# A change to a kernel

A Trainium2 kernel in raw Bass. Each change is traced through the code before it is run; then its result is given, and at the end why.

## The inputs

From the reference program:

~~~python
kernel_name = 'mk_gnn_preln_d4_gnn_r32_5a6da7'
~~~

The reference program's inputs, by name, type and shape:

~~~text
x: float32 [50000, 128]
src: int32 [25000]
dst: int32 [25000]
edge_attr_4: float32 [25000, 4]
L0_gnn_a_i: float32 [128]
L0_gnn_a_j: float32 [128]
L0_gnn_W: float32 [128, 128]
L1_gnn_agg_W: float32 [128, 128]
L1_gnn_agg_b: float32 [128]
L1_gnn_edge_W1: float32 [4, 128]
L1_gnn_edge_b1: float32 [128]
L1_gnn_edge_W2: float32 [128, 1]
L1_gnn_edge_b2: float32 [1]
L1_gnn_upd_W1: float32 [256, 128]
L1_gnn_upd_b1: float32 [128]
L1_gnn_upd_W2: float32 [128, 128]
L1_gnn_upd_b2: float32 [128]
L1_gnn_ln_g: float32 [128]
L1_gnn_ln_b: float32 [128]
L1_gnn_res_W: float32 [128, 128]
L2_gnn_W: float32 [128, 128]
L3_gnn_eps: float32 [1]
L3_gnn_W1: float32 [128, 256]
L3_gnn_b1: float32 [256]
L3_gnn_W2: float32 [256, 128]
L3_gnn_b2: float32 [128]
~~~

## The kernel

This version passes the check below. Parts that the changes do not touch are left out, as marked.

~~~python
from contextlib import ExitStack, contextmanager
import concourse.bass as bass
from concourse import mybir
F32 = mybir.dt.float32
BF16 = mybir.dt.bfloat16
I32 = mybir.dt.int32
ALU = mybir.AluOpType
ACT = mybir.ActivationFunctionType
N = 50000
E = 25000
D = 128
P = 128
ET = -(-E // P)
EP = ET * P
K = 4
EG = ET // K
GC = P * K
PN = P
GN = PN * K
NG = -(-N // GN)
NPAD = NG * GN
# ... lines 22 to 27 stand in the diff
NOWHERE = N + DUMP
LAST = N - (NG - 1) * GN
DW = D + 4
def ds(start, size):
    return bass.ds(start, size)
class Steps:
    def __init__(self, eng, sem, base, passed, between=()):
        self.eng, self.sem, self.value, self.passed, self.between = eng, sem, base, passed, list(between)
    def __call__(self, ins):
        ins.then_inc(self.sem, 1)
        self.value = self.value + 1
        if self.between:
            self.between.pop(0)()
        self.eng.wait_ge(self.sem, self.value)
    def rest(self):
        for emit in self.between:
            emit()
# ... lines 45 to 47 left out
    def __init__(self, t_, name, n, rows=P):
# ... lines 49 to 54 left out
def roots(dve, step, s, last, lo, hi):
    step(last)
    dve.sem_inc(step.passed, 1)
# ... lines 58 to 70 left out
def over(eng, n, unroll, ahead, body):
    loops = (n - ahead) // unroll
    for g in range(unroll):
        body(g, g, 0)
    with eng.Fori(1, loops) as i:
        for b in range(unroll):
            body(unroll * i + b, b, i)
    for g in range(unroll * loops, n):
        body(g, g % unroll, g // unroll)
def wait(eng, s, value):
    if not isinstance(value, int) or value > 0:
        eng.wait_ge(s, value)
def there(g, n):
    return not isinstance(g, int) or 0 <= g < n
def program(nc, a, out):
    with ExitStack() as whole:
        bank = [whole.enter_context(nc.psum_tensor(f"bank{i}", [128, 512], F32)) for i in range(8)]
        def sb(name, shape, dt=F32, ctx=whole):
            return ctx.enter_context(nc.sbuf_tensor(name, shape, dt))
# ... lines 90 to 99 left out
        ident = sb("ident", [128, 128])
        src_t = sb("src_t", [P, ET], I32)
        end_t = sb("end_t", [P, ET], I32)
        where_t = sb("where_t", [P, ET], I32)
        with semaphores(nc, whole) as sem:
            with ExitStack() as ctx:
                esb = lambda name, shape, dt=F32: sb(name, shape, dt, ctx)
                prepare(nc, a, sem, sb, bank, ident, src_t, end_t)
                m_dst = esb("m_dst", [P, ET * D])
                si = esb("si", [P, ET])
                sj = esb("sj", [P, ET])
                alpha = esb("alpha", [P, ET])
                src_p = esb("src_p", [P, ET], I32)
                dst_p = esb("dst_p", [P, ET], I32)
                src_k = esb("src_k", [P, ET], I32)
# ... lines 115 to 122 stand in the diff
        with semaphores(nc, whole) as sem:
            layer1_edges(nc, a, sem, sb, bank, ident, agg0, xs, x1, agg1, wrow, src_t, end_t, gates)
            layer1_nodes(nc, a, sem, sb, bank, ident, x1, agg1, x2)
        with semaphores(nc, whole, last=True) as sem:
            layer2(nc, a, sem, sb, bank, ident, x2, xe, out, src_t, where_t, gates)
            layer3(nc, a, sem, sb, bank, ident, table, xe, share, out, where_t, end_t, gates)
@contextmanager
def semaphores(nc, whole, last=False):
    with ExitStack() as ctx:
        known, kept = {}, {}
        def sem(name, pool=False):
            mine = kept if pool else known
            if name not in mine:
                mine[name] = (whole if pool else ctx).enter_context(nc.semaphore(name))
            return mine[name]
# ... lines 138 to 144 stand in the diff
            @block.sync
            def _(sp):
# ... lines 147 to 159 left out
def prepare(nc, a, sem, sb, bank, ident, src_t, end_t):
    with ExitStack() as ctx:
# ... lines 162 to 168 stand in the diff
                sp.dma_start(nxt_i[:, :], a["nxt_t"]).then_inc(loaded, 16)
                sp.dma_start(src_t[:, :], a["src_t"]).then_inc(loaded, 16)
            @block.gpsimd
            def _(pool):
                pool.memset(ident[:, :], 0.0).then_inc(made, 1)
                pool.wait_ge(made, 1)
                pool.affine_select(out=ident[:, :], in_=ident[:, :], compare_op=ALU.not_equal, fill=1.0,
                                   base=0, pattern=[[-1, 128]], channel_multiplier=1).then_inc(made, 1)
            @block.vector
            def _(dve):
                step = Steps(dve, step_s, 0, None)
                dve.wait_ge(loaded, 48)
                dve.tensor_copy(key[:, :], dst_i[:, :])
# ... lines 182 to 185 left out
def edge_rows(nc, a, sem, sb, bank, ident, agg0, agg1, xs, m_dst, si, sj, src_p, dst_p, src_k, dst_k, ew_t):
    with ExitStack() as ctx:
        t_ = lambda name, shape, dt=F32: sb("a_" + name, shape, dt, ctx)
        zeros = t_("zeros", [PN, FILL * DW])
        R = 4
# ... lines 191 to 193 left out
        ht = [t_(f"ht{b}", [D, GC]) for b in range(2)]
        cur = [t_(f"cur{b}", [P, 2 * K], I32) for b in range(R)]
        ln = [Stats(t_, f"ln{b}", 2 * K) for b in range(2)]
        junk = t_("junk", [P, 2 * K, D])
# ... lines 198 to 209 left out
        made_w, turned, evac, prod, kept = (sem("a_" + s) for s in ("made_w", "turned", "evac", "prod", "kept"))
        stashed = [sem(f"a_stashed{b}") for b in range(R)]
        staged, stats, relued, dots, copied, step_s, hid_mm, hid_done, ew_mm = (
            sem("a_" + s) for s in ("staged", "stats", "relued", "dots", "copied", "step", "hid_mm", "hid_done", "ew_mm"))
# ... lines 214 to 220 stand in the diff
                sp.dma_start(src_p[:, :], a["src"].rearrange("(p t) -> p t", t=ET)).then_inc(consts, 16)
                sp.dma_start(dst_p[:, :], a["dst"].rearrange("(p t) -> p t", t=ET)).then_inc(consts, 16)
                sp.dma_start(src_k[:, :], a["src_k"].rearrange("(p t) -> p t", t=ET)).then_inc(consts, 16)
                sp.dma_start(dst_k[:, :], a["dst_k"].rearrange("(p t) -> p t", t=ET)).then_inc(consts, 16)
                sp.dma_start(ai[:, :], row("L0_gnn_a_i").broadcast_to([P, D])).then_inc(consts, 16)
                sp.dma_start(aj[:, :], row("L0_gnn_a_j").broadcast_to([P, D])).then_inc(consts, 16)
# ... lines 227 to 229 left out
                sp.dma_start(b2[:, :], row("L1_gnn_edge_b2").broadcast_to([P, 1])).then_inc(consts, 16)
                sp.dma_start(w0[:, :], a["L0_gnn_W"]).then_inc(consts, 16)
                sp.wait_ge(zeroed, 1)
                for r in range(0, (N + DUMP - NPAD) // REST, FILL):
                    n = min(FILL, (N + DUMP - NPAD) // REST - r)
                    sp.dma_start(agg0[NPAD + r * REST:NPAD + (r + n) * REST, :].rearrange("(p r) d -> p (r d)", r=n), zeros[0:REST, 0:n * D]).then_inc(filled, 16)
                def stash(j, b, i):
                    sp.wait_ge(gathered[b], 128 * (i + 1))
                    sp.dma_start(xs.rearrange("(p t) d -> p t d", t=ET)[:, ds(j * K, K), :], xg[b][:, K:2 * K, :]).then_inc(stashed[b], 16)
                def supply(j, b, i):
                    wait(sp, hid_mm, j - 1)
                    sp.dma_start(at[b % 2][:, :], a["attr"][:, ds(j * GC, GC)]).then_inc(attr[b % 2], 16)
                    for agg, width in ((agg0, D), (agg1, DW)):
                        sp.dma_start(agg[ds(j * P * FILL, P * FILL), :].rearrange("(p r) d -> p (r d)", r=FILL), zeros[:, 0:FILL * width]).then_inc(filled, 16)
# ... lines 244 to 267 left out
            def _(dve):
                dve.wait_ge(consts, 176)
                def dot(j, c):
                    def one(k, o, h, v):
                        ins = dve.scalar_tensor_tensor(junk[:, o + k, :], h, 1.0, v[:, :], ALU.mult, ALU.mult,
                                                       accum_out=sc[c][:, o + k:o + k + 1])
# ... lines 274 to 290 left out
                def group(j, b, i):
# ... lines 292 to 334 left out
            def _(pe):
                pe.wait_ge(consts, 176)
                def turn(j, b):
# ... lines 338 to 341 left out
                    last.then_inc(turned, 1)
                def times_w(j, b):
                    pe.wait_ge(evac, j + 1)
# ... lines 345 to 347 left out
                    last.then_inc(prod, 1)
# ... lines 349 to 364 left out
                over(pe, EG, 2, 2, weigh)
def softmax(nc, sem, sb, bank, ident, si, sj, dst_p, alpha, earlier, spare, share):
    with ExitStack() as ctx:
        t_ = lambda name, shape: sb("s_" + name, shape, F32, ctx)
        key, e, same, gate, f, f2, bk, w = (t_(n, [P, ET]) for n in ("key", "e", "same", "gate", "f", "f2", "bk", "w"))
        gate_b = t_("gate_b", [P, ET])
        cols = t_("cols", [P, 1])
        row = {n: t_("row_" + n, [1, 128]) for n in
               ("k0", "kl", "cont", "on", "g_on", "g_cont", "onb", "g_onb", "g_contb", "edge", "run", "enter", "rev")}
        step_s, rows_s, cols_s, e1, e2, made, shares, kept = (
# ... lines 375 to 381 stand in the diff
                sp.dma_start(share.rearrange("(p t) -> p t", t=ET), f[:, :]).then_inc(kept, 16)
# ... lines 383 to 395 stand in the diff
                step = Steps(dve, step_s, 0, None)
                def to_row(dst_row, col):
                    step(dve.tensor_copy(cols[:, :], col))
                    dve.sem_inc(rows_s, 1)
# ... lines 400 to 402 left out
                def to_col(src_row):
                    dve.sem_inc(rows_s, 1)
# ... lines 405 to 432 left out
                    step(dve.tensor_tensor_scan(row["run"][0:1, P - 1::-1], row["g_onb"][0:1, P - 1::-1],
                                                row["edge"][0:1, P - 1::-1], -BIG, ALU.add, ALU.max))
# ... lines 435 to 440 left out
                step(dve.tensor_tensor_scan(r["run"], r["g_on"], r["edge"], -BIG, ALU.add, ALU.max))
# ... lines 442 to 446 left out
                dve.tensor_tensor(f[:, :], e[:, :], bk[:, :], ALU.subtract).then_inc(e1, 1)
# ... lines 448 to 451 left out
                    step(dve.tensor_tensor_scan(r["run"], r["on"], r["edge"], 0.0, ALU.mult, ALU.add))
# ... lines 453 to 462 left out
                dve.sem_inc(shares, 1)
# ... lines 464 to 468 left out
            def _(pe):
                for n, kind in enumerate(jobs):
                    pe.wait_ge(rows_s, n + 1)
                    if kind == "row":
                        pe.transpose(bank[0][0:1, 0:P], cols[:, 0:1], ident[0:P, 0:P]).then_inc(cols_s, 1)
                    else:
                        pe.transpose(bank[1][0:P, 0:1], row["enter"][0:1, 0:P], ident[0:1, 0:1]).then_inc(cols_s, 1)
def scatter_by_source(nc, a, sem, sb, bank, ident, agg0, m_dst, alpha, src_p, earlier, spare, ew_t, share, wrow):
# ... lines 477 to 489 stand in the diff
        added = sem("b_added", pool=True)
        HT = ET // 2
        share_r, w_r = t_("share_r", [HT, 2, P]), t_("w_r", [HT, 2, P])
# ... lines 493 to 506 stand in the diff
                sp.wait_ge(weights_out, 16)
            @block.gpsimd
            def _(pool):
                def scatter(j, b, i):
                    pool.wait_ge(indices, j + 1)
# ... lines 512 to 574 stand in the diff
        t_ = lambda name, shape, dt=F32: sb("e_" + name, shape, dt, ctx)
        R, S, B = 6, 3, 4
        ring, two, three = range(R), range(2), range(S)
        w, wa, bias = t_("w", [D, D]), t_("wa", [D, D]), t_("bias", [D, 1])
        from_i = [t_(f"from_i{b}", [P, K], I32) for b in ring]
        to_i = [t_(f"to_i{b}", [P, K], I32) for b in ring]
        keyrow = [t_(f"keyrow{b}", [P, GC + 1], I32) for b in two]
        wb = [t_(f"wb{b}", [P, GC]) for b in two]
        ga, xr = ([t_(f"{n}{b}", [P, K, D]) for b in ring] for n in ("ga", "xr"))
        na, nx = ([t_(f"{n}{b}", [P, 2 * K, D]) for b in ring] for n in ("na", "nx"))
        ln = [Stats(t_, f"ln{b}", K) for b in two]
        h = [t_(f"h{b}", [P, K, D]) for b in two]
        ht, mt, run = ([t_(f"{n}{b}", [D, GC]) for b in two] for n in ("ht", "mt", "run"))
# ... lines 588 to 592 left out
        keys_in, weights_in = ([sem(f"e_{n}{b}") for b in two] for n in ("keys_in", "weights_in"))
        consts, from_set, to_set, gated, gelued, added, step_s, stats, relued, turned, evac, prod, silued, weighed, scanned, back, results = (
            sem("e_" + n) for n in ("consts", "from_set", "to_set", "gated", "gelued", "added", "step", "stats", "relued", "turned", "evac",
                                    "prod", "silued", "weighed", "scanned", "back", "results"))
        marks = sem("e_marks")
        ngelued, nsums = sem("e_ngelued"), sem("e_nsums")
        passed = sem("passed")
        flat = lambda t: t[:, :, :].rearrange("p k d -> p (k d)")
        NR = 2 * GN
# ... lines 602 to 608 stand in the diff
                    sp.dma_start(na[b][:, :, :], rows8(agg0, j)).then_inc(nodes_in[b], 16)
                    if isinstance(j, int) and j == EG - 1:
                        sp.dma_start(nx[b][0:real, :, :], a["x"][j * NR:N, :].rearrange("(p k) d -> p k d", k=2 * K)).then_inc(nodes_in[b], 16)
                    else:
                        sp.dma_start(nx[b][:, :, :], rows8(a["x"], j)).then_inc(nodes_in[b], 16)
                def load_rows(j, b):
                    wait(sp, relued, j - R + 1)
                    sp.dma_start(xr[b][:, :, :], xs[ds(j * GC, GC), :].rearrange("(k p) d -> p k d", p=P)).then_inc(rows_in[b], 16)
                def load_keys(j, b):
                    wait(sp, gated, j - 1)
                    sp.sem_inc(passed, 1)
                    sp.dma_start(keyrow[b % 2][:, :], a["dst_row"][ds(j * GC, GC + 1)].rearrange("(o e) -> o e", o=1)
                                 .broadcast_to([P, GC + 1])).then_inc(keys_in[b % 2], 16)
                    wait(sp, weighed, j - 1)
                    sp.dma_start(wb[b % 2][:, :], wrow[ds(j * GC, GC)].rearrange("(o e) -> o e", o=1)
                                 .broadcast_to([P, GC])).then_inc(weights_in[b % 2], 16)
# ... lines 625 to 627 left out
                def group(j, b, i):
# ... lines 629 to 651 left out
            def _(pool):
# ... lines 653 to 670 left out
                def group(j, b, i):
# ... lines 672 to 689 left out
            def _(dve):
# ... lines 691 to 720 left out
                def scan(j, b):
# ... lines 722 to 725 left out
                    before = run[(b - 1) % 2][:, GC - 1:GC] if there(j - 1, EG) else 0.0
                    dve.tensor_tensor_scan(run[b % 2][:, :], gates[:, ds(j * GC, GC)], mt[b % 2][:, :], before,
                                           ALU.mult, ALU.add).then_inc(scanned, 1)
                def group(j, b, i):
# ... lines 730 to 750 left out
            def _(act):
# ... lines 752 to 764 left out
                def evacuate(j, b):
                    act.wait_ge(turned, j + 1)
                    wait(act, prod, j - 1)
                    act.activation(ht[b % 2][:, :], bank[0][:, 0:GC], ACT.Copy).then_inc(evac, 1)
# ... lines 769 to 777 left out
                def group(j, b, i):
# ... lines 779 to 802 left out
            def _(pe):
# ... lines 804 to 809 left out
                def product(j, b):
                    pe.wait_ge(evac, j + 1)
                    wait(pe, silued, j)
                    pe.matmul(bank[1][:, 0:GC], w[:, :], ht[b % 2][:, :], start=True, stop=True).then_inc(prod, 1)
                def turn_back(j, b):
                    pe.wait_ge(scanned, j + 1)
                    wait(pe, results, j - 1)
                    for k in range(K):
                        last = pe.matmul(bank[2 + b % 2][:, k * D:(k + 1) * D], run[b % 2][:, k * P:(k + 1) * P], wa[:, :], start=True, stop=True)
                    last.then_inc(back, 1)
                def group(j, b, i):
# ... lines 821 to 832 left out
def bias_parts(dve, step, made, row, part, split, ones):
# ... lines 834 to 843 left out
    dve.tensor_copy(split[64:65, :], part[64:65, :]).then_inc(made, 1)
# ... lines 845 to 847 left out
def layer1_nodes(nc, a, sem, sb, bank, ident, x1, agg1, x2):
    with ExitStack() as ctx:
        t_ = lambda name, shape, dt=F32: sb("d_" + name, shape, dt, ctx)
        R, Z, O = 8, 4, 4
        NQ, NR, K2 = NG // 2, 2 * GN, 2 * K
        ring, two = range(R), range(2)
# ... lines 854 to 863 left out
        ht = [t_(f"ht{b}", [D, GN]) for b in range(O)]
        early = [Stats(t_, f"early{b}", K2) for b in range(3)]
        ln = [Stats(t_, f"ln{b}", 2 * K2) for b in two]
        loaded = [sem(f"d_loaded{b}") for b in ring]
        stored = [sem(f"d_stored{b}") for b in range(Z)]
        consts, b2_in, gains_in, made, made_s, first_s, step_s, normed, turned, evac, mm, silued, mo, stats, onormed, scaled, shifted, sums = (
            sem("d_" + s) for s in ("consts", "b2_in", "gains_in", "made", "made_s", "first_s", "step_s", "normed", "turned", "evac",
                                    "mm", "silued", "mo", "stats", "onormed", "scaled", "shifted", "sums"))
        cleared, marked = sem("d_cleared"), sem("d_marked")
        passed = sem("passed")
        flat = lambda ap: ap.rearrange("p k d -> p (k d)")
        half = lambda tile, n: tile[:, n * K:(n + 1) * K, 0:D]
        rows8 = lambda ap, q: ap[ds(q * NR, NR), :].rearrange("(p k) d -> p k d", k=K2)
        def halves(eng, ahead, body):
            def both(q, b, i):
# ... lines 879 to 885 stand in the diff
                    sp.dma_start(x[b][:, :, :], rows8(x1, q)).then_inc(loaded[b], 16)
                    sp.dma_start(ag[b][:, :, :], rows8(agg1, q)).then_inc(loaded[b], 16)
                def move(q, b, i):
                    sp.wait_ge(sums, 2 * (q + 1))
                    sp.sem_inc(passed, 1)
# ... lines 891 to 894 left out
                row = lambda n, to: a[n].rearrange("(o d) -> o d", o=1).broadcast_to([to, D])
# ... lines 896 to 911 left out
            def _(pool):
                def mark(q, b, i):
                    pool.wait_ge(loaded[b], 32 * (i + 1))
                    pool.sem_inc(passed, 1)
                    wait(pool, stored[b % Z], 16 * (2 * i + b // Z))
                    pool.sem_inc(passed, 1)
# ... lines 918 to 923 left out
            def _(dve):
# ... lines 925 to 941 left out
                def group(q, b, i):
# ... lines 943 to 972 left out
            def _(act):
# ... lines 974 to 981 left out
                def evacuate(g, b, n):
                    act.wait_ge(turned, g + 1)
                    wait(act, mo, g - O + 1)
                    act.activation(ht[(2 * b + n) % O][:, :], bank[n][:, 0:GN], ACT.Copy).then_inc(evac, 1)
# ... lines 986 to 1053 left out
class Node3:
# ... lines 1055 to 1059 left out
        self.consts, self.made, self.made_s = sem(nm + "consts"), sem(nm + "made"), sem(nm + "made_s")
    N_CONSTS = 16 * 6
    def load(self, sp, a):
        sp.dma_start(self.eps1[:, :], a["L3_gnn_eps"].rearrange("(o d) -> o d", o=1).broadcast_to([D, 1])).then_inc(self.consts, 16)
        sp.dma_start(self.b2[:, :], a["L3_gnn_b2"].rearrange("(o d) -> o d", o=1).broadcast_to([65, D])).then_inc(self.consts, 16)
# ... lines 1065 to 1069 left out
        step = Steps(dve, self.made_s, 0, None)
# ... lines 1071 to 1085 left out
def layer2(nc, a, sem, sb, bank, ident, x2, xe, out, src_t, where_t, gates):
    with ExitStack() as ctx:
        t_ = lambda name, shape, dt=F32: sb("m_" + name, shape, dt, ctx)
        R, S, B = 6, 3, 4
        two, three = range(2), range(S)
        n3 = Node3(t_, sem, "m_")
        w = t_("w", [D, D])
        pairs = t_("pairs", [P, EG * 2 * K], I32)
        from_i = [t_(f"from_i{b}", [P, 2 * K], I32) for b in range(R)]
        marks, none, src_f = (t_(n, [P, ET]) for n in ("marks", "none", "src_f"))
        xg = [t_(f"xg{b}", [P, 2 * K, DW]) for b in range(R)]
# ... lines 1097 to 1103 stand in the diff
        nt, ut, vt = ([t_(f"{n}{b}", [D, GC]) for b in two] for n in ("nt", "ut", "vt"))
        z = [t_(f"z{b}", [P, 2 * K, D]) for b in three]
# ... lines 1106 to 1114 stand in the diff
        flat = lambda ap: ap.rearrange("p k d -> p (k d)")
        half = lambda tile, n: tile[:, n * K:(n + 1) * K, 0:D]
        NR = 2 * GN
# ... lines 1118 to 1124 stand in the diff
                    sp.dma_start(nx[b][:, :, :], rows8(x2, j)).then_inc(nodes_in[b], 16)
                def keep(j, b):
                    sp.wait_ge(results, j + 1)
                    sp.dma_start(xe[ds(j * GC, GC), :].rearrange("(p k) d -> p k d", k=K), res[b % S][:, :, :]).then_inc(kept[b % S], 16)
                def store(j, b):
                    sp.wait_ge(nsums, 2 * (j + 1))
                    if isinstance(j, int) and j == EG - 1:
                        sp.dma_start(out[j * NR:N, :].rearrange("(p k) d -> p k d", k=2 * K), z[b % S][0:real, :, :]).then_inc(stored[b % S], 16)
# ... lines 1133 to 1140 left out
                sp.dma_start(pairs[:, :], a["pair_t"]).then_inc(w_in, 16)
                sp.dma_start(w[:, :], a["w2t"]).then_inc(w_in, 16)
# ... lines 1143 to 1153 left out
            def _(pool):
                def gather(j, b):
                    wait(pool, results, j - R + 1)
                    pool.sem_inc(passed, 1)
                    pool.wait_ge(from_set, j + 1)
# ... lines 1159 to 1163 left out
                def group(j, b, i):
# ... lines 1165 to 1168 left out
                for b in three:
                    pool.memset(res[b][:, :, D:DW], 0.0).then_inc(cleared, 1)
                over(pool, EG, R, R, group)
            @block.vector
            def _(dve):
                def set_from(j, b):
                    dve.tensor_copy(from_i[b][:, :], pairs[:, ds(j * 2 * K, 2 * K)]).then_inc(from_set, 1)
                def statistics(j, b, i, between):
                    s = ln[b % 2]
                    step = Steps(dve, step_s, j * STATS, passed, between)
                    wait(dve, relued, j - 1)
# ... lines 1180 to 1184 left out
                    dve.tensor_copy(marks[:, ds(j * K, K)].rearrange("p (k o) -> p k o", o=1), xg[b][:, 0:K, D:D + 1])
# ... lines 1186 to 1188 left out
                    minus_mean_over_root(dve, s, 0, 3 * K).then_inc(stats, 1)
# ... lines 1190 to 1193 left out
                def add_rows(j, b, i):
                    wait(dve, kept[b % S], 16 * (2 * i + b // S))
# ... lines 1196 to 1206 stand in the diff
                    if there(j + B, EG):
                        set_from(j + B, (b + B) % R)
                    between = []
                    if there(j - 1, EG):
                        between += [lambda n=n: add_nodes(j - 1, b_, n) for n in two]
# ... lines 1212 to 1219 left out
                dve.wait_ge(w_in, 32)
# ... lines 1221 to 1226 left out
                dve.wait_ge(cleared, S)
# ... lines 1228 to 1236 left out
            def _(act):
                def relu(j, b):
                    s = ln[b % 2]
                    wait(act, turned, j - 1)
                    for k in range(K):
                        ins = act.activation(h[b % 2][:, k, :], xg[b][:, k, 0:D], ACT.Relu, bias=s.nmr[:, k:k + 1], scale=s.rstd[:, k:k + 1])
                    ins.then_inc(relued, 1)
                def node_relu(j, b, n):
                    s = ln[b % 2]
                    act.wait_ge(stats, j + 1)
                    wait(act, nturned, 2 * (j - 2) + n + 1)
                    for k in range(n * K, (n + 1) * K):
# ... lines 1249 to 1258 stand in the diff
                    act.activation(nt[n][:, :], bank[3][:, 0:GC], ACT.Copy).then_inc(nevac, 1)
                def hidden_relu(j, n):
# ... lines 1261 to 1264 left out
                def result(j, b, i, n):
                    act.wait_ge(nout, 2 * j + n + 1)
                    wait(act, stored[b % S], 16 * (2 * i + b // S))
# ... lines 1268 to 1274 stand in the diff
                        node_relu(j + 1, (b + 1) % R, 0)
                    result(j, b, i, 0)
# ... lines 1277 to 1282 left out
                for n in two:
                    node_relu(0, 0, n)
                relu(0, 0)
                over(act, EG, R, 1, group)
            @block.tensor
            def _(pe):
                def turn_nodes(j, b, n):
                    pe.wait_ge(nrelued, 2 * j + n + 1)
                    wait(pe, nevac, 2 * j + n)
                    for k in range(K):
                        last = pe.transpose(bank[3][:, k * P:(k + 1) * P], nh[b % 2][:, n * K + k, :], ident[:, :])
# ... lines 1294 to 1298 left out
                def outer(j, n):
                    o = bank[6 + n]
                    wait(pe, nres, 2 * (j - 1) + n + 1)
                    put_bias(pe, o, n3.ones, n3.b2s)
                    pe.wait_ge(nrelu2, 2 * j + n + 1)
# ... lines 1304 to 1338 stand in the diff
        R, S, B = 6, 3, 4
        HT = ET // 2
        two, three = range(2), range(S)
        n3 = Node3(t_, sem, "n_")
        share_r, share_t = t_("share_r", [HT, 2, P]), t_("share_t", [P, ET])
        from_i = [t_(f"from_i{b}", [P, K], I32) for b in range(R)]
        to_i = [t_(f"to_i{b}", [P, K], I32) for b in three]
        xg = [t_(f"xg{b}", [P, K, DW]) for b in range(R)]
        xd = [t_(f"xd{b}", [P, K, DW]) for b in range(R)]
        ln = [Stats(t_, f"ln{b}", 2 * K) for b in two]
        h = [t_(f"h{b}", [P, 2 * K, D]) for b in two]
        run, rt, ut, vt = ([t_(f"{n}{b}", [D, GC]) for b in two] for n in ("run", "rt", "ut", "vt"))
# ... lines 1351 to 1354 left out
        share_in, share_turned, share_set, from_set, to_set, step_s, stats, relued, turned, scanned, rst, mm, relu2, mo, raw, results = (
            sem("n_" + n) for n in ("share_in", "share_turned", "share_set", "from_set", "to_set", "step", "stats", "relued", "turned",
                                    "scanned", "rst", "mm", "relu2", "mo", "raw", "results"))
# ... lines 1358 to 1364 stand in the diff
                    wait(sp, results, j - R + 1)
                    sp.dma_start(xd[b][:, :, :], xe[ds(j * GC, GC), :].rearrange("(p k) d -> p k d", k=K)).then_inc(rows_in[b], 16)
                def group(j, b, i):
# ... lines 1368 to 1373 left out
                over(sp, EG, R, B, group)
            @block.gpsimd
            def _(pool):
                def gather(j, b):
                    wait(pool, relued, j - R + 1)
                    pool.sem_inc(passed, 1)
                    pool.wait_ge(from_set, j + 1)
                    pool.sem_inc(passed, 1)
# ... lines 1382 to 1385 left out
                def write(j, b):
                    pool.wait_ge(to_set, j + 1)
                    pool.sem_inc(passed, 1)
                    pool.wait_ge(results, j + 1)
                    pool.sem_inc(passed, 1)
                    for k in range(K):
                        pool.indirect_dma_start(
                            out=out[:, :], out_offset=bass.IndirectOffsetOnAxis(ap=to_i[b % S][:, k:k + 1], axis=0),
                            in_=res[b % S][:, k, :], in_offset=None, bounds_check=N - 1, oob_is_err=False).then_inc(written[b % S], 16)
                def group(j, b, i):
# ... lines 1396 to 1407 left out
            def _(dve):
# ... lines 1409 to 1429 left out
                def scan(j, b):
                    dve.wait_ge(turned, j + 1)
                    wait(dve, rst, j)
                    before = run[(b - 1) % 2][:, GC - 1:GC] if there(j - 1, EG) else 0.0
# ... lines 1434 to 1443 left out
                def group(j, b, i):
# ... lines 1445 to 1468 left out
            def _(act):
# ... lines 1470 to 1486 left out
                def group(j, b, i):
# ... lines 1488 to 1495 left out
            def _(pe):
# ... lines 1497 to 1512 left out
                def group(j, b, i):
# ... lines 1514 to 1555 left out
~~~

## The check

Each version is built for the chip and then run in the instruction-level simulator with its race detector on. The run must end, and the outputs must be finite and agree with the reference within bounds. A version can fail by a data race, a semaphore race, a deadlock, NaN or inf, wrong values, a read of memory that it has not written, or a refusal by the build. The simulator fills memory that was never written with NaN and refuses most reads of bytes that still belong to an earlier tile. The race detector takes semaphore waits and drains, with what follows from them, as order. Queue order serves between TensorE's matmuls and transposes, except in the row-tile case below; on another engine it does not order a compute instruction's write after an earlier compute instruction's read, whatever the distance. It also counts as data races, when nothing orders them, two engines on one PSUM bank and 32-partition quadrant, reads included; two matmuls from different row tiles of one tiling mode into one bank and quadrant; and two Pool instructions in which different Q7 cores both read or both write the same 16 partitions, the cores being counted from each operand's start partition. A wait on an engine's compute instruction covers its earlier compute instructions. Most reads of SBUF or PSUM bytes last written under another tensor's name are refused, padding included.

## Change 1, to the kernel above

~~~diff
--- before.py
+++ after.py
@@ -22,6 +22,9 @@
 EPS = 1e-5
 BIG = 1e38
 W = 3
+KB = 7
+GB = ET // KB
+CB = P * KB
 DUMP = W * K * P
 SKIP = 1 << 24
 FILL = 8
@@ -115,8 +118,8 @@
                 dst_k = esb("dst_k", [P, ET], I32)
                 ew_t = esb("ew_t", [P, ET])
                 edge_rows(nc, a, sem, sb, bank, ident, agg0, agg1, xs, m_dst, si, sj, src_p, dst_p, src_k, dst_k, ew_t)
-                earlier = esb("earlier", [P, K, K, P])
-                spare = esb("spare_rows", [P, K])
+                earlier = esb("earlier", [P, KB, P])
+                spare = esb("spare_rows", [P, KB])
                 softmax(nc, sem, sb, bank, ident, si, sj, dst_k, alpha, earlier, spare, share)
                 scatter_by_source(nc, a, sem, sb, bank, ident, agg0, m_dst, alpha, src_k, earlier, spare, ew_t, share, wrow)
         gates = sb("gates", [P, EP], BF16)
@@ -138,7 +141,7 @@
         yield sem
         if last:
             return
-        with nc.Block() as block:
+        with nc.Block(no_gpsimd_drain=True) as block:
             def clear(eng, part):
                 for s in list(known.values())[part::5]:
                     eng.sem_clear(s)
@@ -162,7 +165,7 @@
         loaded, made, step_s = sem("p_loaded"), sem("p_made"), sem("p_step")
         dst_i, nxt_i = sb("dst_i", [P, ET], I32, ctx), sb("nxt_i", [P, ET], I32, ctx)
         key, nxt, isend, tmp = (sb(n, [P, ET], F32, ctx) for n in ("key", "nxt", "isend", "tmp"))
-        with nc.Block() as block:
+        with nc.Block(no_gpsimd_drain=True) as block:
             @block.sync
             def _(sp):
                 sp.dma_start(dst_i[:, :], a["dst_t"]).then_inc(loaded, 16)
@@ -214,7 +217,7 @@
         passed = sem("passed")
         REST = 80
         assert EG * FILL * P == NPAD and (N + DUMP - NPAD) % REST == 0
-        with nc.Block() as block:
+        with nc.Block(no_gpsimd_drain=True) as block:
             @block.sync
             def _(sp):
                 row = lambda n: a[n].rearrange("(o d) -> o d", o=1)
@@ -375,7 +378,7 @@
             sem("s_" + n) for n in ("step", "rows", "cols", "e1", "e2", "made", "shares", "kept"))
         counts = {"step": 0, "t": 0}
         jobs = []
-        with nc.Block() as block:
+        with nc.Block(no_gpsimd_drain=True) as block:
             @block.sync
             def _(sp):
                 sp.wait_ge(shares, 1)
@@ -383,13 +386,11 @@
                 sp.wait_ge(kept, 16)
             @block.gpsimd
             def _(pool):
-                pool.memset(earlier[:, :, :, :], 1.0).then_inc(made, 1)
+                pool.memset(earlier[:, :, :], 1.0).then_inc(made, 1)
                 pool.wait_ge(made, 1)
-                for k in range(K):
-                    last = pool.affine_select(out=earlier[:, k, :, :], in_=earlier[:, k, :, :], compare_op=ALU.is_gt, fill=0.0,
-                                              base=k * P, pattern=[[-P, K], [-1, P]], channel_multiplier=1)
-                last.then_inc(made, 1)
-                pool.iota(spare[:, :], pattern=[[P, K]], base=N, channel_multiplier=1,
+                pool.affine_select(out=earlier[:, KB - 1, :], in_=earlier[:, KB - 1, :], compare_op=ALU.is_ge, fill=0.0,
+                                   base=0, pattern=[[-1, P]], channel_multiplier=1).then_inc(made, 1)
+                pool.iota(spare[:, :], pattern=[[P, KB]], base=N, channel_multiplier=1,
                           allow_small_or_imprecise_dtypes=True).then_inc(made, 1)
             @block.vector
             def _(dve):
@@ -477,13 +478,13 @@
     with ExitStack() as ctx:
         t_ = lambda name, shape, dt=F32: sb("b_" + name, shape, dt, ctx)
         key = t_("key", [P, ET])
-        keyrow = [t_(f"keyrow{b}", [P, GC], I32) for b in range(2)]
-        same = [t_(f"same{b}", [P, K, GC]) for b in range(2)]
-        junk = t_("junk", [P, K, GC])
-        cnt, pick, diff = ([t_(f"{n}{b}", [P, K]) for b in range(2)] for n in ("cnt", "pick", "diff"))
-        idx = [t_(f"idx{b}", [P, K], I32) for b in range(2)]
-        msg = [t_(f"msg{b}", [P, K, D]) for b in range(2)]
-        tot = [t_(f"tot{b}", [P, K, D]) for b in range(2)]
+        keyrow = [t_(f"keyrow{b}", [P, CB], I32) for b in range(2)]
+        same = [[t_(f"same{b}_{k}", [P, k + 1, P]) for k in range(KB)] for b in range(2)]
+        cnt, pick, diff = ([t_(f"{n}{b}", [P, KB]) for b in range(2)] for n in ("cnt", "pick", "diff"))
+        idx = [t_(f"idx{b}", [P, KB], I32) for b in range(2)]
+        msg = [t_(f"msg{b}", [P, KB, D]) for b in range(2)]
+        tot = [t_(f"tot{b}", [P, KB, D]) for b in range(2)]
+        H = KB - K
         keys_in = [sem(f"b_keys_in{b}") for b in range(2)]
         step_s, msgs, summed, totals, indices, first = (
             sem("b_" + s) for s in ("step", "msgs", "summed", "totals", "indices", "first"))
@@ -493,14 +494,14 @@
         share_in, ew_turned, weights, weights_out = (sem("b_" + n) for n in ("share_in", "ew_turned", "weights", "weights_out"))
         rows2 = lambda ap: ap.rearrange("(h q p) -> q h p", h=2, p=P)
         passed = sem("passed")
-        with nc.Block() as block:
+        with nc.Block(no_gpsimd_drain=True) as block:
             @block.sync
             def _(sp):
                 def load_keys(j, b, i):
                     wait(sp, msgs, j - 1)
-                    sp.dma_start(keyrow[b][:, :], a["src_p"][ds(j * K, K), :].rearrange("(o k) p -> o (k p)", o=1)
-                                 .broadcast_to([P, GC])).then_inc(keys_in[b], 16)
-                over(sp, EG, 2, 1, load_keys)
+                    sp.dma_start(keyrow[b][:, :], a["src_p"][ds(j * KB, KB), :].rearrange("(o k) p -> o (k p)", o=1)
+                                 .broadcast_to([P, CB])).then_inc(keys_in[b], 16)
+                over(sp, GB, 2, 1, load_keys)
                 sp.dma_start(share_r[:, :, :], rows2(share)).then_inc(share_in, 16)
                 sp.wait_ge(weights, 1)
                 sp.dma_start(rows2(wrow), w_r[:, :, :]).then_inc(weights_out, 16)
@@ -512,63 +513,61 @@
                     pool.sem_inc(passed, 1)
                     pool.wait_ge(totals, j + 1)
                     pool.sem_inc(passed, 1)
-                    wait(pool, added, 64 * j)
-                    pool.sem_inc(passed, 1)
-                    for k in range(K):
+                    wait(pool, added, 16 * KB * j)
+                    pool.sem_inc(passed, 1)
+                    for k in range(KB):
                         pool.indirect_dma_start(
                             out=agg0[:, :], out_offset=bass.IndirectOffsetOnAxis(ap=idx[b][:, k:k + 1], axis=0),
                             in_=tot[b][:, k, :], in_offset=None, compute_op=ALU.add).then_inc(added, 16)
-                over(pool, EG, 2, 1, scatter)
-                pool.wait_ge(added, 64 * EG)
+                over(pool, GB, 2, 1, scatter)
+                pool.wait_ge(added, 16 * KB * GB)
             @block.vector
             def _(dve):
                 dve.tensor_copy(key[:, :], src_p[:, :]).then_inc(first, 1)
                 dve.wait_ge(first, 1)
                 def group(j, b, i):
-                    step = Steps(dve, step_s, j * 4, passed)
+                    step = Steps(dve, step_s, j * 3, passed)
                     wait(dve, summed, j - 1)
                     dve.wait_ge(keys_in[b], 16 * (i + 1))
-                    for k in range(K):
-                        t = j * K + k
+                    for k in range(KB):
+                        t = j * KB + k
                         dve.tensor_scalar(msg[b][:, k, :], m_dst[:, ds(t * D, D)], alpha[:, ds(t, 1)], None, ALU.mult)
-                        last = dve.tensor_scalar(same[b][:, k, :], keyrow[b][:, :], key[:, ds(t, 1)], None, ALU.is_equal)
+                        last = dve.scalar_tensor_tensor(same[b][k][:, :, :].rearrange("p o q -> p (o q)"), keyrow[b][:, 0:(k + 1) * P],
+                                                        key[:, ds(t, 1)], earlier[:, KB - 1 - k:KB, :].rearrange("p o q -> p (o q)"),
+                                                        ALU.is_equal, ALU.mult, accum_out=cnt[b][:, k:k + 1])
                     step(last)
                     dve.sem_inc(msgs, 1)
-                    for k in range(K):
-                        last = dve.scalar_tensor_tensor(junk[:, k, :], same[b][:, k, :], 1.0,
-                                                        earlier[:, k, :, :].rearrange("p j q -> p (j q)"),
-                                                        ALU.mult, ALU.mult, accum_out=cnt[b][:, k:k + 1])
-                    step(last)
-                    dve.tensor_scalar(pick[b][:, :], cnt[b][:, :], 0.5, None, ALU.is_lt)
-                    step(dve.tensor_tensor(diff[b][:, :], key[:, ds(j * K, K)], spare[:, :], ALU.subtract))
+                    dve.tensor_scalar(pick[b][:, :], cnt[b][:, :], 1.5, None, ALU.is_lt)
+                    step(dve.tensor_tensor(diff[b][:, :], key[:, ds(j * KB, KB)], spare[:, :], ALU.subtract))
                     step(dve.tensor_tensor(cnt[b][:, :], diff[b][:, :], pick[b][:, :], ALU.mult))
-                    wait(dve, added, 64 * (j - 1))
+                    wait(dve, added, 16 * KB * (j - 1))
                     dve.tensor_tensor(idx[b][:, :], cnt[b][:, :], spare[:, :], ALU.add).then_inc(indices, 1)
-                over(dve, EG, 2, 1, group)
+                over(dve, GB, 2, 1, group)
                 dve.wait_ge(share_in, 16)
                 dve.wait_ge(ew_turned, 1)
                 dve.tensor_tensor(w_r[:, :, :].rearrange("q h p -> q (h p)"), share_r[:, :, :].rearrange("q h p -> q (h p)"),
-                                  bank[2][0:HT, 0:2 * P], ALU.mult).then_inc(weights, 1)
+                                  bank[4][0:HT, 0:2 * P], ALU.mult).then_inc(weights, 1)
             @block.scalar
             def _(act):
                 def sums_out(j, b, i):
                     act.wait_ge(summed, j + 1)
-                    wait(act, added, 64 * (j - 1))
-                    act.activation(tot[b][:, :, :].rearrange("p k d -> p (k d)"), bank[b][0:P, 0:K * D], ACT.Copy).then_inc(totals, 1)
-                over(act, EG, 2, 1, sums_out)
+                    wait(act, added, 16 * KB * (j - 1))
+                    act.activation(tot[b][:, 0:K, :].rearrange("p k d -> p (k d)"), bank[2 * b][0:P, 0:K * D], ACT.Copy)
+                    act.activation(tot[b][:, K:KB, :].rearrange("p k d -> p (k d)"), bank[2 * b + 1][0:P, 0:H * D], ACT.Copy).then_inc(totals, 1)
+                over(act, GB, 2, 1, sums_out)
             @block.tensor
             def _(pe):
                 def sums(j, b, i):
                     pe.wait_ge(msgs, j + 1)
                     wait(pe, totals, j - 1)
-                    for o in range(K):
-                        for k in range(K):
-                            last = pe.matmul(bank[b][0:P, o * D:(o + 1) * D], same[b][:, k, o * P:(o + 1) * P],
-                                             msg[b][:, k, :], start=(k == 0), stop=(k == K - 1))
+                    for o in range(KB):
+                        for k in range(o, KB):
+                            last = pe.matmul(bank[2 * b + o // K][0:P, o % K * D:(o % K + 1) * D], same[b][k][:, o, :],
+                                             msg[b][:, k, :], start=(k == o), stop=(k == KB - 1))
                     last.then_inc(summed, 1)
-                over(pe, EG, 2, 1, sums)
+                over(pe, GB, 2, 1, sums)
                 for h in range(2):
-                    last = pe.transpose(bank[2][0:HT, h * P:(h + 1) * P], ew_t[:, h * HT:(h + 1) * HT], ident[:, :])
+                    last = pe.transpose(bank[4][0:HT, h * P:(h + 1) * P], ew_t[:, h * HT:(h + 1) * HT], ident[:, :])
                 last.then_inc(ew_turned, 1)
 def layer1_edges(nc, a, sem, sb, bank, ident, agg0, xs, x1, agg1, wrow, src_t, end_t, gates):
     with ExitStack() as ctx:
@@ -602,7 +601,7 @@
         rows8 = lambda ap, j: ap[ds(j * NR, NR), :].rearrange("(p k) d -> p k d", k=2 * K)
         real = (N - (EG - 1) * NR) // (2 * K)
         assert EG * NR == NPAD and real * 2 * K == N - (EG - 1) * NR
-        with nc.Block() as block:
+        with nc.Block(no_gpsimd_drain=True) as block:
             @block.sync
             def _(sp):
                 def load_nodes(j, b):
@@ -879,7 +878,7 @@
                 for n in two:
                     body(2 * q + n, q, b, n, i)
             over(eng, NQ, R, ahead, both)
-        with nc.Block() as block:
+        with nc.Block(no_gpsimd_drain=True) as block:
             @block.sync
             def _(sp):
                 def load(q, b):
@@ -1097,7 +1096,6 @@
         nx = [t_(f"nx{b}", [P, 2 * K, DW]) for b in range(R)]
         ln = [Stats(t_, f"ln{b}", 3 * K) for b in two]
         h = [t_(f"h{b}", [P, K, D]) for b in two]
-        ht = [t_(f"ht{b}", [D, GC]) for b in two]
         run = [t_(f"run{b}", [D, GC]) for b in two]
         res = [t_(f"res{b}", [P, K, DW]) for b in three]
         nh = [t_(f"nh{b}", [P, 2 * K, D]) for b in two]
@@ -1106,9 +1104,9 @@
         gathered = [sem(f"m_gathered{b}", pool=True) for b in range(R)]
         nodes_in = [sem(f"m_nodes_in{b}") for b in range(R)]
         kept, stored = ([sem(f"m_{n}{b}") for b in three] for n in ("kept", "stored"))
-        w_in, from_set, cleared, step_s, stats, relued, turned, evac, prod, scanned, back, results = (
-            sem("m_" + n) for n in ("w_in", "from_set", "cleared", "step", "stats", "relued", "turned", "evac",
-                                    "prod", "scanned", "back", "results"))
+        w_in, from_set, cleared, step_s, stats, relued, turned, scanned, back, results = (
+            sem("m_" + n) for n in ("w_in", "from_set", "cleared", "step", "stats", "relued", "turned",
+                                    "scanned", "back", "results"))
         nrelued, nturned, nevac, nmm, nrelu2, nout, nres, nsums = (
             sem("m_" + n) for n in ("nrelued", "nturned", "nevac", "nmm", "nrelu2", "nout", "nres", "nsums"))
         passed = sem("passed")
@@ -1118,7 +1116,7 @@
         rows8 = lambda ap, j: ap[ds(j * NR, NR), :].rearrange("(p k) d -> p k d", k=2 * K)
         real = (N - (EG - 1) * NR) // (2 * K)
         assert EG * NR == NPAD and real * 2 * K == N - (EG - 1) * NR
-        with nc.Block() as block:
+        with nc.Block(no_gpsimd_drain=True) as block:
             @block.sync
             def _(sp):
                 def load_nodes(j, b):
@@ -1196,11 +1194,11 @@
                     dve.wait_ge(back, j + 1)
                     dve.tensor_tensor(res[b % S][:, :, 0:D], bank[2][0:P, 0:K * D].rearrange("p (k d) -> p k d", k=K), half(xg[b], 1), ALU.add).then_inc(results, 1)
                 def scan(j, b):
-                    dve.wait_ge(prod, j + 1)
+                    dve.wait_ge(turned, j + 1)
                     wait(dve, back, j - 1)
                     wait(dve, scanned, j)
                     before = run[(b - 1) % 2][:, GC - 1:GC] if there(j - 1, EG) else 0.0
-                    dve.tensor_tensor_scan(run[b % 2][:, :], gates[:, ds(j * GC, GC)], bank[1][:, 0:GC], before,
+                    dve.tensor_tensor_scan(run[b % 2][:, :], gates[:, ds(j * GC, GC)], bank[b % 2][:, 0:GC], before,
                                            ALU.mult, ALU.add).then_inc(scanned, 1)
                 def group(j, b, i):
                     b_, i_ = (b - 1) % R, (i if b else i - 1)
@@ -1249,10 +1247,6 @@
                         ins = act.activation(nh[b % 2][:, k, :], nx[b][:, k, 0:D], ACT.Relu, bias=s.nmr[:, K + k:K + k + 1],
                                              scale=s.rstd[:, K + k:K + k + 1])
                     ins.then_inc(nrelued, 1)
-                def evacuate(j, b):
-                    act.wait_ge(turned, j + 1)
-                    wait(act, prod, j - 1)
-                    act.activation(ht[b % 2][:, :], bank[0][:, 0:GC], ACT.Copy).then_inc(evac, 1)
                 def node_evacuate(j, n):
                     act.wait_ge(nturned, 2 * j + n + 1)
                     wait(act, nmm, 2 * (j - 1) + n + 1)
@@ -1268,7 +1262,6 @@
                     act.activation(flat(half(z[b % S], n)), bank[6 + n][0:P, 0:K * D], ACT.Relu).then_inc(nres, 1)
                 def group(j, b, i):
                     node_evacuate(j, 0)
-                    evacuate(j, b)
                     hidden_relu(j, 0)
                     node_evacuate(j, 1)
                     if there(j + 1, EG):
@@ -1304,35 +1297,30 @@
                     n3.outer(pe, o, ut[n], vt[n]).then_inc(nout, 1)
                 def turn(j, b):
                     pe.wait_ge(relued, j + 1)
-                    wait(pe, evac, j)
-                    for k in range(K):
-                        last = pe.transpose(bank[0][:, k * P:(k + 1) * P], h[b % 2][:, k, :], ident[:, :])
+                    wait(pe, scanned, j - 1)
+                    for k in range(K):
+                        last = pe.transpose(bank[b % 2][:, k * P:(k + 1) * P], h[b % 2][:, k, :], ident[:, :])
                     last.then_inc(turned, 1)
-                def product(j, b):
-                    pe.wait_ge(evac, j + 1)
-                    wait(pe, scanned, j)
-                    pe.matmul(bank[1][:, 0:GC], w[:, :], ht[b % 2][:, :], start=True, stop=True).then_inc(prod, 1)
-                def turn_back(j, b):
+                def sums_times_w(j, b):
                     pe.wait_ge(scanned, j + 1)
                     wait(pe, results, j)
                     for k in range(K):
-                        last = pe.transpose(bank[2][:, k * D:(k + 1) * D], run[b % 2][:, k * P:(k + 1) * P], ident[:, :])
+                        last = pe.matmul(bank[2][0:P, k * D:(k + 1) * D], run[b % 2][:, k * P:(k + 1) * P], w[:, :], start=True, stop=True)
                     last.then_inc(back, 1)
                 def group(j, b, i):
                     turn_nodes(j, b, 0)
                     turn(j, b)
                     hidden(j, 0)
                     turn_nodes(j, b, 1)
-                    product(j, b)
                     outer(j, 0)
                     hidden(j, 1)
                     if there(j - 1, EG):
-                        turn_back(j - 1, (b - 1) % R)
+                        sums_times_w(j - 1, (b - 1) % R)
                     outer(j, 1)
                 pe.wait_ge(w_in, 32)
                 pe.wait_ge(n3.made, 1)
                 over(pe, EG, R, 1, group)
-                turn_back(EG - 1, (EG - 1) % R)
+                sums_times_w(EG - 1, (EG - 1) % R)
 def layer3(nc, a, sem, sb, bank, ident, table, xe, share, out, where_t, end_t, gates):
     with ExitStack() as ctx:
         t_ = lambda name, shape, dt=F32: sb("n_" + name, shape, dt, ctx)
@@ -1358,7 +1346,7 @@
         passed = sem("passed")
         flat = lambda ap: ap.rearrange("p k d -> p (k d)")
         N_STATS = STATS + 1
-        with nc.Block() as block:
+        with nc.Block(no_gpsimd_drain=True) as block:
             @block.sync
             def _(sp):
                 def load_rows(j, b):
~~~

### Trace

1. Hunks in order.
 - Constants: KB=7, GB=ET//KB, CB=P*KB.
 - `earlier` becomes [P,7,P] and `spare` [P,7].
 - Nine blocks take `no_gpsimd_drain=True`: clear, prepare, edge_rows, softmax, scatter, layer1 edges, layer1 nodes, layer2, layer3.
 - Softmax: the Pool masks only block 6 of `earlier`.
 - scatter_by_source: groups of 7 columns, triangular `same[b][k]`, no `junk`, banks 0-4, three steps a group, `added` counted in 112s.
 - layer2: `ht`, `evac`, `prod`, `evacuate` and `product` go; the scan reads bank 0 or 1, and `sums_times_w` multiplies by `w` after it.

2. Constants. ET = ceil(25000/128) = 196, and 196 = 28*7, so GB=28 leaves no remainder; CB=896. `spare` runs from N to N+895, and DUMP = 3*4*128 = 1536. The row range holds.

3. Mask. `base=0, pattern=[[-1, P]], channel_multiplier=1` with `is_ge` keeps q <= p. Blocks 0-5 stay ones. For tile k, `earlier[:, KB - 1 - k:KB, :]` has k+1 blocks, the last triangular, matching `keyrow[b][:, 0:(k + 1) * P]`. At k=0 that is 128 columns, at k=6 it is 896. `cnt` therefore counts earlier edges of equal key plus the edge itself, so a first occurrence gives 1 and `1.5 ... is_lt` picks it. Any other gets 2 or more and goes to its own spare row. No row repeats within a group.

4. Sums. Does the halved matrix still give the full total? For o, `for k in range(o, KB)` contracts p of `same[b][k][:, o, :]` with `msg`. Output q collects its own edge and all later ones of equal key. If q is the first occurrence, that is every one of them. A partial total arises only where `idx` points to the dump rows. Starts fall at k=o and stops at k=6, so every accumulation group closes before the next opens in that bank. The Trainium skill's PSUM page says a start clears bits, not data, over the bank; finished neighbours survive. Blocks 0-3 fill 512 columns of bank 2b, blocks 4-6 fill 384 of bank 2b+1.

5. Loop counts. `over(…, 28, 2, 1)`: loops=13; bodies 0 and 1, then pairs from the loop, then 26 and 27 with i=13. `keys_in[b]` waits 16, 32, ..., 224, and each slot gets 14 loads. Steps: printed `step` calls are `last`, `diff` and `cnt`, three, equal to `j * 3`. The final `added` value is 112*28 = 3136, the old 64*49.

6. Reuse in scatter.
 - At j=2, slot 0: the DVE waits `summed` >= 1, so PE has finished `same[0]` and `msg[0]` of group 0.
 - The key load waits `msgs` >= 1; that increment follows `step(last)`, which covers every reader of `keyrow[0]`.
 - The PE waits `totals` >= 1; that increment sits on the second ACT copy and covers the first, so banks 0 and 1 are free.
 - ACT waits `added` >= 112 before `tot[0]`, and the DVE likewise before `idx[0]`.
 - At j=26 the values are 25, 25, 25 and 2800.

7. Same-engine reuse. `cnt[b]` is read by the `idx` add of j-2 and rewritten at j by `accum_out`. Is that write ordered? The steps of j-1 wait on later DVE instructions, which cover that add. `pick` reads `cnt` before the multiply rewrites it, with `step(diff)` between. Removing `junk` takes away the second `step(last)`, but the accumulators are now made before the first one.

8. Operands. `scalar_tensor_tensor` takes an int32 `keyrow`, an fp32 pointer scalar and an fp32 mask, writing fp32 with an fp32 accumulator. All start at partition 0. The skill's Vector pages say inputs are converted to fp32 with exactness below 2^24, and the old comparison used the same pair of dtypes. The stated int32 rejection concerns the accumulator read, and `cnt` is fp32.

9. Space in scatter. `same` is 2*28*512 = 28672 bytes against 24576 for the old `same` and `junk`. `keyrow`, `msg` and `tot` add 3072 each, and `earlier` drops 4608. Growth is about 8.5 KiB. With `m_dst` at 100352 bytes, the printed tensors come to about 166000, far from the limit of about 208 KiB.

10. `bank[4]`. The PE transposes into columns 0-255 after all sums; the DVE reads `bank[4][0:HT, ...]` after `ew_turned` >= 1. ACT reads only banks 0-3. No two engines meet in bank 4.

11. layer2 algebra. The old value was the scan of w^T h^T, then transposed. The new matmul gives run^T w. The scan combines columns only, so if the gates agree across feature partitions it commutes with `w`; layer 1 already uses that form with `wa`. Shapes [D,P] and [D,D] give [P,D].

12. layer2 waits. `turn(j)` waits `scanned` >= j-1, meaning scan j-2 has read bank j%2. Scan j waits `turned` >= j+1, and `back` >= j-1 frees `run[j%2]`. `sums_times_w(j)` waits `results` >= j before bank 2. At j=0 and 1 the turn wait falls away; at j=48 it is 47. R=6 is even, so b%2 equals j%2.

13. Removed waits. `evacuate` held `turned` and `prod`, `product` held `evac` and `scanned`. `relu` keeps its own `wait(act, turned, j - 1)`. `results` still follows `back`, `scanned`, `turned`, `relued`, so the gather's reuse of `xg` stays covered. The PE waits for less than before and still reaches `sums_times_w(j-1)` in the same place, so no cycle appears. `w` is covered by `pe.wait_ge(w_in, 32)`.

14. Drain flag. Does Pool work outlive a block? In scatter, `pool.wait_ge(added, 16 * KB * GB)` closes the DMAs. layer2's clears meet `dve.wait_ge(cleared, S)`. `ident`, `earlier` and `spare` increment `made`; the waits for their last values are not printed (lines 182-185 and 464-468), nor are the endings of several Pool queues. This stays open, with no printed line showing a failure.

15. Weighing. Arithmetic, slots, banks and counts close on printed lines. The riskiest new access is the scan reading alternating bank 0 or 1, closed by `wait(pe, scanned, j - 1)` and `dve.wait_ge(turned, j + 1)`. The remaining doubt is the skipped Pool drain, where a data race on `ident` or `earlier` would come first. The forecast is a pass.

Verdict before the run: it passes the check (chance of passing: 70 in 100).

### Result

The version failed with a data race.

~~~text
RaceCondition: Single-core race (core 0)
READ(ident) without proper synchronization with prior op WRITE(ident) which is Pool instruction #7, but this READ is only synchronized with Pool instructions through #5.
Prior Instruction I-59 :  PL TensorScalarAffineSelect out=[dt.float32@ident_set:[[128, 128], [1, 128]]] in=[R[Pool_val_1065353216_60], dt.float32@ident_set:[[128, 128], [1, 128]]] base=0 pattern=[[-1, 128]] channel_multiplier=1 compare_op=AluOpType.not_equal fill_value=nan  update:S[p_made]++1
Current Instruction I-601 : DVE TensorTensor out=[dt.float32@a_wi_set:[[128, 128], [1, 128]]] in=[dt.float32@a_w0_set:[[128, 128], [1, 128]], dt.float32@ident_set:[[128, 128], [1, 128]]] op=AluOpType.add  update:S[a_made_w]++1
~~~

## Trying a fix

Step 14 found it: the write of `ident` is Pool instruction #7, updating `p_made`, but the DVE read I-601 is ordered only through #5. `prepare` lost its drain, so its Pool queue must wait `made` >= 2; softmax, `made` >= 3. That orders every later reader and keeps the flag.

~~~diff
--- before.py
+++ after.py
@@ -178,4 +178,5 @@
                 pool.affine_select(out=ident[:, :], in_=ident[:, :], compare_op=ALU.not_equal, fill=1.0,
                                    base=0, pattern=[[-1, 128]], channel_multiplier=1).then_inc(made, 1)
+                pool.wait_ge(made, 2)
             @block.vector
             def _(dve):
@@ -393,4 +394,5 @@
                 pool.iota(spare[:, :], pattern=[[P, KB]], base=N, channel_multiplier=1,
                           allow_small_or_imprecise_dtypes=True).then_inc(made, 1)
+                pool.wait_ge(made, 3)
             @block.vector
             def _(dve):
~~~

In `prepare` the memset and the `affine_select` bring `made` to 2; in softmax the `iota` brings its `made` to 3. Each new wait follows its last increment in the same queue, so it cannot deadlock, and the block's end passes the order on to `ident`, `earlier` and `spare`. No space changes. The remaining risk is another block whose left-out Pool lines relied on the drain, or a fault in the sums or in layer2 that this race hid. Chance of passing: 80 in 100.

The patched version passed the check.

The run confirms that a Pool wait on the last count, carried over the block's end, orders the `ident` readers. This cures the fault and keeps the flag on all nine blocks; it was not run on a chip. "must wait" is too strong: a wait at the readers or the drain would also serve. "Step 14 found it" overstates: it left the place open. The softmax wait was not tested alone, so its need is unproven.

## Why change 1 failed

The deciding rule comes from the message, whose checker takes waits and drains as order. The Trainium skill's PSUM page agrees: a sequencer waits for earlier instructions to be dispatched, not completed, whereas a drain waits until the engine is idle. In the passing kernel the Pool drain at the end of `prepare` protected the same lines.

On a chip the order is missing too. Whether stale bytes would be read is not run. DVE first waits for DMAs in both blocks, so the write has probably landed by then, but no rule guarantees it.

The trace in hindsight. Step 14 reached the place and left it: "This stays open, with no printed line showing a failure." Step 15 even named "a data race on `ident` or `earlier`" and still forecast a pass. It assumed some wait replaced the drain.

The printed code spoke against that. DVE enters `edge_rows` on `consts`, and the softmax PE block reads `ident` after waiting on `rows_s` alone. The removed drains were the only visible order between `prepare` and these readers, so a new order had to be shown.

Step 14's doubt about `earlier` and `spare` was not reported in the failing run. The patched version waits for their last increment in the Pool queue, so it does not depend on unseen waits there. It passes with the flag on all nine blocks, so the flag alone was not the fault. The recounted numbers of steps 2, 5, 6 and 9 hold.

To carry over. When a change drops the Pool drain at a block's end, list each buffer the Pool reads or writes in that block and find, for every later access that conflicts with it, a wait or an explicit drain that covers the Pool's last access. The wait may stand ahead of that later access, or on any engine before a block's end that carries the order on. Without one, the dropped drain was the order.
